# A change to a kernel

A Trainium2 kernel in raw Bass. Each change is traced through the code before it is run; then its result is given, and at the end why.

## The inputs

From the reference program:

~~~python
kernel_name = 'mk_sandwich_d2_jaxref_r8_8b0e7a'
~~~

The reference program's inputs, by name, type and shape:

~~~text
L0_attn_hidden_states: float32 [8, 256, 128]
L0_attn_Wq: float32 [128, 128]
L0_attn_bq: float32 [128]
L0_attn_Wqa: float32 [128, 16]
L0_attn_bqa: float32 [16]
L0_attn_Wk: float32 [128, 128]
L0_attn_bk: float32 [128]
L0_attn_Wka: float32 [128, 16]
L0_attn_bka: float32 [16]
L0_attn_Wt: float32 [128, 128]
L0_attn_bt: float32 [128]
L0_ffn_Wqkv: float32 [6, 128, 3072]
L0_ffn_q_scale: float32 [6, 64]
L0_ffn_k_scale: float32 [6, 64]
L0_ffn_Wo: float32 [6, 1024, 128]
L0_ffn_ln_g: float32 [6, 128]
L0_ffn_ln_b: float32 [6, 128]
L0_ffn_W1: float32 [6, 128, 682]
L0_ffn_b1: float32 [6, 682]
L0_ffn_W2: float32 [6, 341, 128]
L0_ffn_b2: float32 [6, 128]
L1_attn_W_left: float32 [256, 128]
L1_attn_conv_w: float32 [256, 1, 4]
L1_attn_conv_b: float32 [256]
L1_attn_W_delta: float32 [256, 256]
L1_attn_b_delta: float32 [256]
L1_attn_W_B: float32 [16, 256]
L1_attn_W_C: float32 [16, 256]
L1_attn_A_log: float32 [16]
L1_attn_W_right: float32 [256, 128]
L1_attn_ln_g: float32 [256]
L1_attn_ln_b: float32 [256]
L1_attn_W_out: float32 [128, 256]
L1_ffn_gate_w: float32 [128, 8]
L1_ffn_w1: float32 [8, 128, 512]
L1_ffn_w2: float32 [8, 512, 128]
~~~

## The kernel

This version passes the check below. Parts that the changes do not touch are left out, as marked.

~~~python
from contextlib import ExitStack
import numpy as np
import concourse.bass as bass
from concourse import mybir
F32 = mybir.dt.float32
ALU = mybir.AluOpType
ACT = mybir.ActivationFunctionType
AX = mybir.AxisListType
B, S, C = 8, 256, 128
T = B * S
CH = 512
NCH = T // CH
H0, DH0 = 16, 8
DEPTH, HEADS, DH, WIN = 6, 16, 64, 32
INNER = HEADS * DH
NP = HEADS // 2
UNIT = 512
NU = T // UNIT
# ... lines 19 to 26 left out
def view(buf, col, *pattern, p0=0, rows=128):
    a = buf[p0:p0 + rows, 0:1]
    return bass.AP(a.tensor, a.offset + col, [[a.ap[0][0], rows]] + [list(x) for x in pattern])
# ... lines 30 to 44 left out
    def sb(self, name, cols, rows=128):
        return self.mem.enter_context(self.nc.sbuf_tensor(name, [rows, cols], F32))
# ... lines 47 to 51 left out
class Norm:
# ... lines 53 to 70 left out
    def root(self, act, bank, eps, c):
        act.wait_ge(self.var, self.n + c + 1)
        act.activation(self.q[:, self.cols(c)], bank[:, :], ACT.Ln, bias=eps).then_inc(self.rs0, 1)
        act.wait_ge(self.rs0, self.n + c + 1)
        act.activation(self.q[:, self.cols(c)], self.q[:, self.cols(c)], ACT.Exp, scale=-0.5).then_inc(self.rs, 1)
    def scale(self, dve, dst, c):
        dve.wait_ge(self.cen, self.n + c + 1)
        dve.wait_ge(self.rs, self.n + c + 1)
        dve.tensor_tensor(dst[:, self.cols(c)], self.c[:, self.cols(c)], self.q[:, self.cols(c)], ALU.mult).then_inc(self.out, 1)
# ... lines 80 to 95 left out
    def vector_scale(self, dve, dst, add_to=None, added=None):
        for c in range(NCH):
            if add_to is not None and c:
                self.add(dve, dst, add_to, added, c - 1)
            self.scale(dve, dst, c)
# ... lines 101 to 103 left out
    for to, of in pairs:
        eng.dma_start(to, of).then_inc(sem, 16)
    return 16 * len(pairs)
def additive_attention(nc, io, x, con):
    scale = 1.0 / float(np.sqrt(DH0))
    with Pool(nc) as m:
# ... lines 110 to 116 left out
        sb = m.sb("a_sb", 2, rows=H0)
        rc, raw = m.sb("a_rcp", B), m.sb("a_raw", B)
# ... lines 119 to 161 left out
        def _(act):
# ... lines 163 to 171 left out
            for turn in range(2):
                for b in range(B):
                    if b % 2 == 0:
                        act.wait_ge(s_low, turn * NCH + b // 2 + 2)
                    act.activation(w[:, b * S:b * S + S], bank[b // 2][0:H0, (b % 2) * S:(b % 2) * S + S], ACT.Exp,
                                   scale=scale, bias=low[:, b:b + 1], accum_out=sm[:, b:b + 1]).then_inc(s_exp, 1)
            for b in range(B):
                if b % 2 == 0:
                    act.wait_ge(s_pooled, NCH + b // 2 + 1)
                act.activation(h[:, b * S:(b + 1) * S], q[:, b * S:(b + 1) * S], ACT.Copy,
                               scale=pool_k[:, b:b + 1]).then_inc(s_wv, 1)
            n2.scalar(act, bank, con.eps)
        @block.vector
        def _(dve):
# ... lines 186 to 188 left out
            dve.tensor_scalar(sb[:, :], sbias[:, :], scale, None, ALU.mult).then_inc(s_low, 1)
            dve.wait_ge(s_low, 1)
            for turn, (src, pooled) in enumerate(((q, pool_q), (k, pool_k))):
                for c in range(NCH):
# ... lines 193 to 196 left out
                    dve.tensor_scalar(mx[:, two], mx[:, two], sbias[:, turn:turn + 1], -scale, ALU.add,
                                      ALU.mult).then_inc(s_max, 1)
                    dve.wait_ge(s_max, 2 * n + 2)
                    dve.tensor_scalar(low[:, two], mx[:, two], sb[:, turn:turn + 1], None, ALU.add).then_inc(s_low, 1)
                for c in range(NCH):
# ... lines 202 to 205 left out
                        dve.wait_ge(s_q, c + 1)
                    dve.tensor_tensor(prod[:, a], bank[4 + c][:, :], src[:, a], ALU.mult).then_inc(s_prod, 1)
                    dve.wait_ge(s_prod, 3 * n + 2)
                    dve.tensor_reduce(raw[:, two], view(prod, c * CH, [S, 2], [1, S]), AX.X, ALU.add).then_inc(s_prod, 1)
                    dve.wait_ge(s_prod, 3 * n + 3)
                    dve.tensor_tensor(pooled[:, two], raw[:, two], rc[:, two], ALU.mult).then_inc(s_pooled, 1)
                    dve.wait_ge(s_pooled, n + 1)
                    if turn == 0:
                        dve.wait_ge(s_k, c + 1)
                        for b in (2 * c, 2 * c + 1):
                            dve.tensor_scalar(k[:, b * S:(b + 1) * S], k[:, b * S:(b + 1) * S], pool_q[:, b:b + 1],
                                              None, ALU.mult).then_inc(s_mqk, 1)
                dve.wait_ge(s_mqk, B)
            for c in range(NCH):
                dve.wait_ge(s_tmm, c + 1)
                dve.scalar_tensor_tensor(out=prod[:, c * CH:(c + 1) * CH], in0=bank[c][:, :], scalar=bias[:, 2:3],
                                         in1=q[:, c * CH:(c + 1) * CH], op0=ALU.add, op1=ALU.add).then_inc(s_y, 1)
            dve.wait_ge(s_y, NCH)
            n2.vector_centre(dve, bank, prod)
            n2.vector_scale(dve, h, x, s_x)
def need(eng, sem, value):
    if not isinstance(value, int) or value > 0:
        eng.wait_ge(sem, value)
def local_attention(nc, io, x, con):
    NI = DEPTH * NU
    LAST = NI - 1
    with Pool(nc) as m:
        YB = S + 1
        y = m.sb("y_t", B * YB)
        flat = m.sb("f_flat", T)
        ps = m.mem.enter_context(nc.psum_tensor("f_ps", [128, 8 * CH], F32))
        wq, wk, wv, wo = (m.sb(f"f_{n}", INNER) for n in ("wq", "wk", "wv", "wo"))
        w1, w2 = m.sb("f_w1", 2 * DI), m.sb("f_w2", 3 * C)
        cols = m.sb("f_cols", DEPTH * 13)
        fcol = m.sb("f_fcol", 9)
        base_c, base_s = m.sb("f_basec", 2 * S), m.sb("f_bases", 2 * S)
        tab_c, tab_s = m.sb("f_tabc", 2 * S), m.sb("f_tabs", 2 * S)
        same_head, ident = m.sb("f_same", C), m.sb("f_ident", C)
        mask, halves = m.sb("f_mask", 4 * 64), m.sb("f_halves", 2)
        maskb = m.mem.enter_context(nc.sbuf_tensor("f_maskb", [128, 4 * 64], mybir.dt.bfloat16))
        identb = m.mem.enter_context(nc.sbuf_tensor("f_identb", [128, C], mybir.dt.bfloat16))
# ... lines 247 to 253 stand in the diff
        mx, sm, rc = m.sb("f_max", 8), m.sb("f_sum", 8), m.sb("f_rcp", 8)
        ptz = m.sb("f_ptz", 8 * 96)
        o = m.sb("f_o", NP * UNIT)
        cen, sq2, xn = (m.sb(f"f_{n}", UNIT) for n in ("cen", "sq2", "xn"))
        gate, hid = m.sb("f_gate", 3 * UNIT), m.sb("f_hid", 3 * UNIT)
        sem = {n: m.sem("f_" + n) for n in (
            "const wv0 wv1 wqk0 wqk1 wo w1 w2 zero flat v_mm v a_mm raw sq n_mm ln rn shuf turned straight rot qk s_mm max "
            "shift exp sum rcp p t_mm ptz pv_mm o wo_mm y1 mean cen sq2 var ln2 rs2 scaled xn g_mm gelu h_mm hid "
            "w2_mm y2 fcol tab seen cross").split()}
        bank = lambda k, n=1: view(ps, k * CH, *([[CH, n]] if n > 1 else []), [1, CH])
        pair_of = lambda buf, col, p0=0, rows=128: view(buf, col, [S, 2], [1, S], p0=p0, rows=rows)
        shifted = lambda u: view(y, 2 * u * YB, [YB, 2], [1, S])
        tokens = lambda u, g: view(y, 2 * u * YB + g, [YB, 2], [1, S], p0=64 * g, rows=64)
        Y0, H0_, G0 = NU, 1, 1
        GBANK = (2, 0, 1)
        n2_out = o[:, T:2 * T]
        n2_bank = [bank(4 + c) for c in range(NCH)]
        added = m.sem("f_added")
        ended = lambda c: NI - NU + c + 1 + Y0
        def iterations(eng, slot, behind):
            for j in range(5, 8):
                slot(-1, NU - 1, j, False, True, False)
            for j in range(8):
                slot(0, 0, j, True, True, False)
            with eng.Fori(0, DEPTH - 1) as turn:
                for c in range(1, NU + 1):
                    for j in range(8):
                        slot(turn * NU + c, c % NU, j, True, True, True)
            for i in range(NI - NU + 1, LAST):
                for j in range(8):
                    slot(i, i % NU, j, True, True, True)
            for j in range(8):
                slot(LAST, NU - 1, j, True, False, True)
            for j in range(8):
                slot(NI, 0, j, False, False, True)
                behind(j)
        consts = [(cols[:, :], io["f_cols"]), (base_c[:, :], io["k_cos"]), (base_s[:, :], io["k_sin"]),
                  (same_head[:, :], io["k_same"]), (ident[:, :], io["k_ident"]), (mask[:, :], io["k_mask"]),
                  (halves[:, :], io["k_halves"])]
        n_const = 16 * len(consts)
        NL = NU * NP
        def load_in(sp, r, k):
            half = slice(k * CH, k * CH + CH)
            sp.dma_start(wq[:, half], io["f_wq"][r][:, half]).then_inc(sem[f"wqk{k}"], 16)
            sp.dma_start(wk[:, half], io["f_wk"][r][:, half]).then_inc(sem[f"wqk{k}"], 16)
            sp.dma_start(wv[:, half], io["f_wv"][r][:, half]).then_inc(sem[f"wv{k}"], 16)
        def load_out(sp, r):
            sp.dma_start(wo[:, :], io["f_wo"][r]).then_inc(sem["wo"], 16)
        def load_ffn(sp, r):
            sp.dma_start(w1[:, :], io["f_w1"][r]).then_inc(sem["w1"], 16)
            sp.dma_start(w2[:, :], io["f_w2"][r]).then_inc(sem["w2"], 16)
        def half_of(buf, g):
            a = buf[g:g + 1, 0:1]
            return bass.AP(a.tensor, a.offset, [[2 * a.ap[0][0], 64], [1, 2 * UNIT]])
        def swap(sp, n):
            need(sp, sem["raw"], n + 1)
# ... lines 310 to 325 stand in the diff
                if not first and n == 11:
                    need(sp, sem["h_mm"], r * NU * 3)
                    need(sp, sem["w2_mm"], r * NU)
                    load_ffn(sp, r)
                for k in range(2):
                    if more and n == NL - 5 + 4 * k:
                        need(sp, sem["a_mm"], r * NL + n + 1)
                        need(sp, sem["v_mm"], r * NL + n + 1)
                        load_in(sp, r + 1, k)
        n1 = Norm(m, con, "f_ln1", (o, o[:, T:2 * T]))
        n1_banks = [bank(k) for k in range(8)]
        n2 = Norm(m, con, "f_ln2", (v, v[:, T:2 * T]))
        body = ExitStack()
        block = body.enter_context(nc.Block())
        @block.sync
        def _(sp):
            load(sp, sem["const"], consts)
            load_in(sp, 0, 0)
            load_in(sp, 0, 1)
            load_out(sp, 0)
            load_ffn(sp, 0)
            layer(sp, 0, True, True)
            with sp.Fori(1, DEPTH - 1) as r:
                layer(sp, r, False, True)
            layer(sp, DEPTH - 1, False, False)
        @block.tensor
        def _(pe):
            def gather(sm_, value):
                if not isinstance(value, int) or value > 0:
                    pe.wait_ge(sm_, value)
                    pe.sem_inc(sem["seen"], 1)
            def values(i, m, q):
                need(pe, sem["y2"], i - NU + 1 + Y0)
                need(pe, sem[f"wv{q // 4}"], (i // NU) * 16 + 16)
                need(pe, sem["v"], i * 8 + q)
                if q == 0:
                    need(pe, sem["gelu"], i * 3 - 6 + 1 + G0)
                for b in range(2):
                    at = (2 * m + b) * YB + 64 * (q % 4)
                    mm = pe.matmul(view(ps, 2 * CH, [1, CH], p0=64 * b, rows=64), y[:, at:at + 64],
                                   wv[:, CH * (q // 4):CH * (q // 4) + CH], start=True, stop=True)
                mm.then_inc(sem["v_mm"], 1)
            def project(i, m, j):
                need(pe, sem["y2"], i - NU + 1 + Y0)
                need(pe, sem[f"wqk{j // 4}"], (i // NU) * 32 + 32)
                if j == 0:
                    need(pe, sem["gelu"], i * 3 - 6 + 3 + G0)
                need(pe, sem["ln"], i * 8 + j)
                pe.matmul(pair_of(ps, 0), wq[:, 128 * j:128 * j + 128], shifted(m), start=True, stop=True)
                pe.matmul(pair_of(ps, CH), wk[:, 128 * j:128 * j + 128], shifted(m), start=True,
# ... lines 376 to 381 stand in the diff
                            to = 64 * h if b == 0 else 64 - 64 * h
                            mm = pe.matmul(view(ps, CH * b + S * t, [1, S], p0=to, rows=64),
                                           same_head[64 * h:64 * h + 64, 64 * h:64 * h + 64],
                                           sq[64 * h:64 * h + 64, UNIT * t + S * b:UNIT * t + S * b + S], start=True, stop=True)
                mm.then_inc(sem["n_mm"], 1)
            def scores(i, j):
                gather(sem["qk"], i * 8 + j + 1)
                gather(sem["p"], i * 8 + j)
                if isinstance(i, int) and i + j == 0:
                    pe.wait_ge(sem["zero"], 2)
                    pe.sem_inc(sem["seen"], 1)
                t = qk[j % 2]
                for h in range(2):
                    pe.matmul(view(ps, (4 + h) * CH, [1, 256]), identb[:, :], maskb[:, :], start=True, stop=False,
                              skip_group_check=True)
                for w in range(UNIT // WIN):
                    for h in range(2):
                        keys = (view(t, KOFF + WIN * w, [-WIN, 2], [1, WIN], p0=64 * h, rows=64) if w % 2 == 0
                                else view(t, KOFF + WIN * (w - 1), [1, 2 * WIN], p0=64 * h, rows=64))
                        four, b = w // 4 % 2, w // 8
                        mm = pe.matmul(view(ps, (4 + h) * CH + (2 * four + b) * 64, [1, 64], p0=WIN * (w % 4), rows=WIN),
                                       t[64 * h:64 * h + 64, WIN * w:WIN * w + WIN], keys, start=False, stop=True,
                                       skip_group_check=True)
                mm.then_inc(sem["s_mm"], 1)
            def turn(i, j):
                need(pe, sem["p"], i * 8 + j + 1)
                need(pe, sem["ptz"], i * 8 + j)
                need(pe, sem["o"], i * 8 + j)
                for t in range(4):
                    mm = pe.transpose(view(ps, 6 * CH + 128 * t, [1, 128]), s[j % 2][:, 128 * t:128 * t + 128], ident[:, :])
                mm.then_inc(sem["t_mm"], 1)
            def mix(i, j):
                gather(sem["ptz"], i * 8 + j + 1)
                gather(sem["o"], i * 8 + j)
                if j % 4 == 0:
                    gather(sem["v"], i * 8 + j + 4)
                for p in range(4):
                    n = 96 if p < 3 else 64
                    for h in range(2):
                        for b in range(2):
                            mm = pe.matmul(view(ps, (6 + b) * CH + S * b + 64 * p, [1, n], p0=64 * h, rows=64),
                                           v[64 * b:64 * b + 64, p * INNER + 128 * j + 64 * h:p * INNER + 128 * j + 64 * h + 64],
# ... lines 424 to 426 left out
            def wo_part(i, lo, hi):
                need(pe, sem["o"], i * 8 + hi)
                if lo == 0:
                    need(pe, sem["wo"], (i // NU) * 16 + 16)
                    need(pe, sem["y2"], i + Y0)
                for j in range(lo, hi):
                    mm = pe.matmul(bank(3), wo[:, 128 * j:128 * j + 128], o[:, UNIT * j:UNIT * j + UNIT],
# ... lines 434 to 442 left out
            def gate_mm(i, f):
                if f == 0:
                    need(pe, sem["xn"], i + 1)
                    need(pe, sem["w1"], (i // NU) * 16 + 16)
# ... lines 447 to 455 left out
            def w2_mm(i):
                need(pe, sem["w2"], (i // NU) * 16 + 16)
                need(pe, sem["hid"], i * 3 + 3 + H0_)
                for f, (f0, n) in enumerate(FB):
                    mm = pe.matmul(bank(3), w2[0:n, f * C:f * C + C], hid[0:n, f * UNIT:f * UNIT + UNIT],
                                   start=(f == 0), stop=(f == 2))
                mm.then_inc(sem["w2_mm"], 1)
            def slot(i, m, j, run, more, before):
                k = i - 1
                has, u, a = (run, i, j + 2) if j < 6 else (more, i + 1, j - 6)
                had1, u1, b1 = (run, i, j - 1) if j >= 1 else (before, k, 7)
                had2, u2, b2 = (run, i, j - 2) if j >= 2 else (before, k, j + 6)
                mu, mk = (m if j < 6 else (m + 1) % NU), (m - 1) % NU
                if run:
                    scores(i, j)
                if before and j == 6:
                    need(pe, sem["ln"], i * 8 + 8 if run else 0)
# ... lines 473 to 476 left out
                if has:
# ... lines 478 to 486 left out
                if before and j == 3:
                    mean(k, mk)
                if before and j == 4:
                    variance(k)
                if before and j == 6:
                    hid_mm(k, 1)
                if before and j == 7:
                    w2_mm(k)
                if has:
                    norms(u, a)
                if had1:
                    turn(u1, b1)
                if before and j == 5:
                    if run:
                        need(pe, sem["v"], i * 8 + 8)
                    gate_mm(k, 0)
                    hid_mm(k, 0)
                if before and j == 6:
                    hid_mm(k, 2)
            n1.tensor(pe, con.ones, n1_banks, x)
            pe.wait_ge(sem["const"], n_const)
            pe.wait_ge(sem["zero"], 1)
            pe.wait_ge(n1.out, n1.n + NCH)
            def behind(j):
                if j == 6:
                    n2.var_mm(pe, con.ones, n2_bank[0], 0)
                if j == 7:
                    n2.var_mm(pe, con.ones, n2_bank[1], 1)
                for c in {2: range(3), 7: range(3, 4)}.get(j, ()):
                    pe.wait_ge(sem["flat"], c + 1)
                    n2.mean_mm(pe, con.ones, n2_bank[c], flat, c)
                if j == 7:
                    n2.var_mm(pe, con.ones, n2_bank[2], 2)
                    n2.var_mm(pe, con.ones, n2_bank[3], 3)
            iterations(pe, slot, behind)
        @block.scalar
        def _(act):
            def value_copy(i, q):
                need(act, sem["v_mm"], i * 8 + q + 1)
                if q % 4 == 0:
                    need(act, sem["pv_mm"], i * 8 - 4 + q)
                act.activation(view(v, INNER * (q % 4) + CH * (q // 4), [1, CH]), bank(2), ACT.Copy).then_inc(sem["v"], 1)
# ... lines 529 to 545 stand in the diff
                need(act, sem["pv_mm"], i * 8 + j)
                act.activation(view(ptz, 32, [96, 8], [1, 32]), view(ps, 6 * CH + 32, [64, 8], [1, 32]), ACT.Copy)
                act.activation(view(ptz, 0, [96, 8], [1, 32]), view(ps, 6 * CH, [64, 8], [1, 32]), ACT.Copy,
                               scale=halves[:, 0:1])
                act.activation(view(ptz, 64, [96, 7], [1, 32]), view(ps, 6 * CH + 64, [64, 7], [1, 32]), ACT.Copy,
                               scale=halves[:, 1:2]).then_inc(sem["ptz"], 1)
            def out_copy(i, j):
                need(act, sem["pv_mm"], i * 8 + j + 1)
                if j == 0:
                    need(act, sem["wo_mm"], i)
                act.activation(view(o, UNIT * j, [S, 2], [1, S]), view(ps, 6 * CH, [CH + S, 2], [1, S]),
                               ACT.Copy).then_inc(sem["o"], 1)
            def gelu(i, f):
                n = FB[f][1]
                need(act, sem["g_mm"], i * 3 + f + 1)
                act.activation(gate[0:n, f * UNIT:f * UNIT + UNIT], view(ps, GBANK[f] * CH, [1, CH], rows=n),
                               ACT.Gelu, bias=fcol[0:n, 5 + f:6 + f]).then_inc(sem["gelu"], 1)
            def slot(i, m, j, run, more, before):
                k = i - 1
                has, u, a = (run, i, j + 2) if j < 6 else (more, i + 1, j - 6)
                had1, u1, b1 = (run, i, j - 1) if j >= 1 else (before, k, 7)
                had2, u2, b2 = (run, i, j - 2) if j >= 2 else (before, k, j + 6)
                if j == 0 and m == 1:
                    nc.scalar.preload_act_table_set(ACT_SET)
                if before and j == 6:
                    gelu(k, 1)
                    gelu(k, 2)
                    nc.scalar.preload_act_table_set(ACT_SET)
                if before and j == 4:
                    need(act, sem["cen"], k + 1)
                    act.activation(sq2[:, :], cen[:, :], ACT.Square).then_inc(sem["sq2"], 1)
                if run:
                    need(act, sem["shift"], i * 8 + j + 1)
                    act.activation(view(ps, 4 * CH, [CH, 2], [1, S]), view(s[j % 2], 0, [S, 2], [1, S]),
                                   ACT.Exp, scale=8.0).then_inc(sem["exp"], 1)
                if had2 and j == 6:
                    out_copy(u2, b2)
                if has:
                    raw_copy(u, a)
                if had2 and j != 6:
                    out_copy(u2, b2)
                if has:
                    value_copy(u, a)
                if before and j == 4:
                    need(act, sem["var"], k + 1)
                    act.activation(sq2[:, :], bank(3), ACT.Ln, bias=con.eps).then_inc(sem["ln2"], 1)
                    need(act, sem["ln2"], k + 1)
                    act.activation(bank(3), sq2[:, :], ACT.Exp, scale=-0.5).then_inc(sem["rs2"], 1)
                if before and j == 5:
                    need(act, sem["scaled"], k + 1)
                    act.activation(xn[:, :], xn[:, :], ACT.Identity, scale=fcol[:, 0:1], bias=fcol[:, 1:2]).then_inc(sem["xn"], 1)
                if has:
                    inverse_norm(u, a)
                if had1:
                    spread(u1, b1)
                if before and j == 5:
                    gelu(k, 0)
            nc.scalar.preload_act_table_set(ACT_SET)
            n1.scalar(act, n1_banks, con.eps)
            act.wait_ge(sem["const"], n_const)
            def behind(j):
                if j == 5:
                    for c in range(3):
                        n2.square(act, c)
                if j == 6:
                    n2.root(act, n2_bank[0], con.eps, 0)
                if j == 7:
                    n2.root(act, n2_bank[1], con.eps, 1)
                    n2.square(act, 3)
                    n2.root(act, n2_bank[2], con.eps, 2)
                    n2.root(act, n2_bank[3], con.eps, 3)
# ... lines 617 to 636 stand in the diff
            def tables(i):
                need(dve, sem["straight"], i * 8)
                need(dve, sem["turned"], i * 8)
                for k in range(2):
                    for tab, base, n in ((tab_c, base_c, 0), (tab_s, base_s, 1)):
# ... lines 642 to 657 stand in the diff
                t = s[j % 2]
                need(dve, sem["s_mm"], i * 8 + j + 1)
                dve.tensor_reduce(view(mx, 0, [4, 2], [1, 4]), view(ps, 4 * CH, [CH, 2], [64, 4], [1, 64]), AX.X,
                                  ALU.max).then_inc(sem["max"], 1)
                need(dve, sem["max"], i * 8 + j + 1)
                need(dve, sem["t_mm"], i * 8 + j - 1)
# ... lines 664 to 675 stand in the diff
            def hidden(i, f):
                n = FB[f][1]
                need(dve, sem["h_mm"], i * 3 + f + 1)
                need(dve, sem["gelu"], i * 3 + f + 1 + G0)
                dve.scalar_tensor_tensor(out=hid[0:n, f * UNIT:f * UNIT + UNIT], in0=view(ps, 3 * CH, [1, CH], rows=n),
                                         scalar=fcol[0:n, 2 + f:3 + f], in1=gate[0:n, f * UNIT:f * UNIT + UNIT],
                                         op0=ALU.add, op1=ALU.mult).then_inc(sem["hid"], 1)
            def slot(i, m, j, run, more, before):
                k = i - 1
                has, u, a = (run, i, j + 2) if j < 6 else (more, i + 1, j - 6)
                next1, u1, a1 = (run, i, j + 1) if j < 7 else (more, i + 1, 0)
                mk = (m - 1) % NU
                if run:
                    soft_a(i, j)
                if before and j == 6:
# ... lines 691 to 702 stand in the diff
                    need(dve, sem["wo_mm"], k + 1)
                    for g in range(2):
                        ins = dve.tensor_tensor(tokens(mk, g), tokens(mk, g), pair_of(ps, 3 * CH, 64 * g, 64), ALU.add)
                    ins.then_inc(sem["y1"], 1)
                if before and j == 3:
                    need(dve, sem["gelu"], k * 3 + G0)
                    dve.tensor_scalar(fcol[:, :], cols[:, bass.ds((k // NU) * 13 + 4, 9)], 1.0, None, ALU.mult).then_inc(sem["fcol"], 1)
# ... lines 710 to 717 stand in the diff
                    dve.tensor_tensor(xn[:, :], cen[:, :], bank(3), ALU.mult).then_inc(sem["scaled"], 1)
                if before and j == 7:
                    need(dve, sem["w2_mm"], k + 1)
                    for g in range(2):
                        ins = dve.scalar_tensor_tensor(out=tokens(mk, g), in0=pair_of(ps, 3 * CH, 64 * g, 64),
                                                       scalar=fcol[64 * g:64 * g + 64, 8:9], in1=tokens(mk, g),
                                                       op0=ALU.add, op1=ALU.add)
                    ins.then_inc(sem["y2"], 1)
            dve.sem_inc(sem["y2"], Y0)
            dve.sem_inc(sem["hid"], H0_)
            dve.sem_inc(sem["gelu"], G0)
            dve.memset(view(y, 0, [YB, B], [1, 1], p0=64, rows=64), 0.0)
            for t in qk:
                mm = dve.memset(t[:, UNIT:KOFF], 0.0)
            mm.then_inc(sem["zero"], 1)
            n1.vector_centre(dve, n1_banks, x)
            for c in range(NCH):
                dve.wait_ge(n1.cen, n1.n + c + 1)
                dve.wait_ge(n1.rs, n1.n + c + 1)
                for g in range(2):
                    ins = dve.tensor_tensor(tokens(c, g), pair_of(n1.c, c * CH, 64 * g, 64),
                                            pair_of(n1.q, c * CH, 64 * g, 64), ALU.mult)
                ins.then_inc(n1.out, 1)
            dve.wait_ge(n1.out, n1.n + NCH)
            dve.wait_ge(sem["zero"], 1)
            dve.wait_ge(sem["const"], n_const)
            dve.tensor_copy(maskb[:, :], mask[:, :])
            dve.tensor_copy(identb[:, :], ident[:, :]).then_inc(sem["zero"], 1)
            def behind(j):
                for c in {1: range(3), 7: range(3, 4)}.get(j, ()):
                    dve.wait_ge(sem["y2"], ended(c))
                    for g in range(2):
                        ins = dve.tensor_scalar(pair_of(flat, c * CH, 64 * g, 64), tokens(c, g), 1.0, None, ALU.mult)
                    ins.then_inc(sem["flat"], 1)
                for c in {3: range(3), 7: range(3, 4)}.get(j, ()):
                    dve.wait_ge(sem["flat"], c + 1)
                    n2.centre(dve, n2_bank[c], flat, c)
                for c in range(NCH if j == 7 else 0):
                    n2.scale(dve, n2_out, c)
                    n2.add(dve, n2_out, x, added, c)
            iterations(dve, slot, behind)
        body.close()
def state_space(nc, io, x, con):
    BF16 = mybir.dt.bfloat16
    K = DN // 128
    with Pool(nc) as m:
        ps = m.mem.enter_context(nc.psum_tensor("s_ps", [128, 8 * CH], F32))
# ... lines 765 to 779 left out
        sem = {n: m.sem("s_" + n) for n in (
            "load pick left_mm left conv xl right_mm gate dpre_mm dpre dabs dexp dlog bc_mm bc split "
            "a_in a0 a1 a2 zero dx fin b_mm c_mm c_in decay drive scan prod acc gated mean cen sq var lv rstd nrm aff o_mm o").split()}
# ... lines 783 to 800 left out
        def _(pe):
# ... lines 802 to 857 left out
            pe.wait_ge(sem["split"], 12)
            spread(0, 0, 0)
            for b, (h, k) in enumerate(BLOCKS):
# ... lines 861 to 873 left out
                if b + 1 < len(BLOCKS):
                    if b == 1:
                        pe.wait_ge(sem["split"], 24)
# ... lines 877 to 903 left out
        def _(act):
# ... lines 905 to 935 left out
            act.activation(ae[:, :], ae[:, :], ACT.Exp, scale=-1.0).then_inc(sem["a1"], 1)
            act.wait_ge(sem["a1"], 1)
            act.activation(al[:, :], ae[:, :], ACT.Ln, bias=1.0).then_inc(sem["a2"], 1)
            def soft(h):
                for k in range(K):
                    a = slice(k * T + h * H, k * T + h * H + H)
                    act.wait_ge(sem["dabs"], 2 * K * (h + 1))
                    act.activation(left[:, a], left[:, a], ACT.Exp, scale=-1.0).then_inc(sem["dexp"], 1)
                    act.wait_ge(sem["dexp"], h * K + k + 1)
                    act.activation(left[:, a], left[:, a], ACT.Ln, bias=1.0).then_inc(sem["dlog"], 1)
# ... lines 946 to 951 left out
            def step(h, k, i, n, par):
                need(act, sem["scan"], i)
                act.activation(view(ps, DB * CH + 1, [S, B // 2], [1, S - 1]),
                               view(delta, k * T + h * H + 1, [S, B // 2], [1, S - 1]),
                               ACT.Exp, scale=aneg[:, bass.ds(n, 1)]).then_inc(sem["decay"], 1)
# ... lines 957 to 973 left out
            def affine(c):
                for k in range(K):
                    act.wait_ge(sem["nrm"], K * c + k + 1)
                    act.activation(ysum[:, part(k, c)], ysum[:, part(k, c)], ACT.Identity, scale=cols[:, 8 * k + 6:8 * k + 7],
                                   bias=cols[:, 8 * k + 7:8 * k + 8]).then_inc(sem["aff"], 1)
            for c in range(NCH):
                a = slice(c * CH, c * CH + CH)
                act.wait_ge(sem["var"], c + 1)
                act.activation(z[:, a], bank(c), ACT.Ln, bias=con.eps).then_inc(sem["lv"], 1)
                act.wait_ge(sem["lv"], c + 1)
                act.activation(z[:, a], z[:, a], ACT.Exp, scale=-0.5).then_inc(sem["rstd"], 1)
# ... lines 985 to 992 left out
        def _(pool):
            pool.wait_ge(sem["load"], n_load)
            pool.tensor_copy(pick[:, :], dx[0:96, :]).then_inc(sem["pick"], 1)
            def step(i, par):
# ... lines 997 to 999 left out
                pool.tensor_tensor(prod[par][:, :], st[par][:, :], cs[par][:, :], ALU.mult).then_inc(sem["prod"], 1)
# ... lines 1001 to 1006 left out
        def _(dve):
# ... lines 1008 to 1010 left out
            for c in range(NCH):
                for k in range(K):
# ... lines 1013 to 1015 left out
                    dve.tensor_scalar(delta[:, part(k, c)], left[:, part(k, c)], tap(3), tap(4), ALU.mult,
                                      ALU.add).then_inc(sem["conv"], 1)
                    for s in range(1, 4):
                        dve.wait_ge(sem["conv"], n + s)
                        dve.scalar_tensor_tensor(out=view(delta, at + s, [S, 2], [1, S - s]),
                                                 in0=view(left, at, [S, 2], [1, S - s]), scalar=tap(3 - s),
                                                 in1=view(delta, at + s, [S, 2], [1, S - s]),
                                                 op0=ALU.mult, op1=ALU.add).then_inc(sem["conv"], 1)
            def split(c):
                a, n = slice(c * CH, c * CH + CH), 6 * c
                dve.wait_ge(sem["bc"], c + 1)
                dve.tensor_copy(parts[0:32, a], bc[:, a]).then_inc(sem["split"], 1)
                dve.wait_ge(sem["split"], n + 1)
                dve.tensor_tensor(res[:, a], bc[:, a], parts[0:32, a], ALU.subtract).then_inc(sem["split"], 1)
                dve.wait_ge(sem["split"], n + 2)
                dve.tensor_copy(bc_part[:, a], res[:, a]).then_inc(sem["split"], 1)
                dve.wait_ge(sem["split"], n + 3)
                dve.tensor_tensor(bc[:, a], res[:, a], bc_part[:, a], ALU.subtract).then_inc(sem["split"], 1)
                dve.tensor_copy(parts[32:64, a], bc_part[:, a]).then_inc(sem["split"], 1)
                dve.wait_ge(sem["split"], n + 4)
                dve.tensor_copy(parts[64:96, a], bc[:, a]).then_inc(sem["split"], 1)
            split(0)
            split(1)
# ... lines 1039 to 1043 left out
            dve.tensor_scalar(aneg[:, :], aneg[:, :], -1.0, None, ALU.mult).then_inc(sem["a_in"], 1)
            dve.wait_ge(sem["pick"], 1)
            def drives(h):
                for k in range(K):
# ... lines 1048 to 1055 left out
                    dve.tensor_tensor(dx[:, a], delta[:, a], xl[:, a], ALU.mult).then_inc(sem["dx"], 1)
                dve.wait_ge(sem["dx"], 3 * K * (h + 1))
            drives(0)
            split(2)
# ... lines 1060 to 1062 left out
            def drive(h, k, i, par):
                dve.wait_ge(sem["b_mm"], i + 1)
                need(dve, sem["prod"], i - 1)
                dve.tensor_tensor(st[par][:, :], dx[:, k * T + h * H:k * T + h * H + H], view(ps, BB * CH, [1, H]),
                                  ALU.mult).then_inc(sem["drive"], 1)
            def scan(i, par):
                dve.wait_ge(sem["drive"], i + 1)
                dve.wait_ge(sem["decay"], i + 1)
                dve.tensor_tensor_scan(st[par][:, :], view(ps, DB * CH, [1, H]), st[par][:, :], 0.0, ALU.mult,
                                       ALU.add).then_inc(sem["scan"], 1)
            def gated(b):
# ... lines 1074 to 1076 left out
                dve.tensor_tensor(ysum[:, a], gate[:, a], view(ps, YB * CH, [1, H]), ALU.mult).then_inc(sem["gated"], 1)
# ... lines 1078 to 1081 left out
            for b, (h, k) in enumerate(BLOCKS):
# ... lines 1083 to 1093 left out
                if b == 0:
                    split(3)
# ... lines 1096 to 1102 left out
            for c in range(NCH):
                dve.wait_ge(sem["rstd"], c + 1)
                for k in range(K):
                    dve.wait_ge(sem["sq"], K * c + k + 1)
                    dve.tensor_tensor(ysum[:, part(k, c)], ysum[:, part(k, c)], z[:, c * CH:c * CH + CH], ALU.mult).then_inc(sem["nrm"], 1)
# ... lines 1108 to 1110 left out
def experts(nc, io, x, con):
    BE, HB = B * E8, HID // 128
    with Pool(nc) as m:
        ps = m.mem.enter_context(nc.psum_tensor("e_ps", [128, 8 * CH], F32))
# ... lines 1115 to 1129 left out
        names = ("score max sub exp sum rcp prob zn_mm zn row_mm row top strike mark count slot back_mm sn hot gather xin "
                 "weigh turn_mm back h_mm h y_mm y out_mm out").split()
        sem = {n: m.sem("e_" + n) for n in names}
# ... lines 1133 to 1152 left out
        def _(pe):
# ... lines 1154 to 1173 left out
            def gather(g):
                pe.wait_ge(sem["hot"], 2 * g + 2)
                for b in (2 * g, 2 * g + 1):
                    if b == 0:
                        pe.wait_ge(sem["zn"], 4)
                    if b >= 2:
                        pe.wait_ge(sem["xin"], b - 1)
                    for half in range(2):
                        t = 2 * b + half
                        at = half * 1024 + (b % 2) * CH
                        mm = pe.matmul(bank(b % 2), zn[:, 128 * t:128 * t + 128], hot[g % 2][:, at:at + CH],
                                       start=(half == 0), stop=(half == 1))
                    mm.then_inc(sem["gather"], 1)
# ... lines 1187 to 1196 left out
            gather(0)
            for g in range(4):
                if g < 3:
                    gather(g + 1)
# ... lines 1201 to 1232 left out
        def _(act):
# ... lines 1234 to 1236 left out
            act.activation(pn[:, :], pn[:, :], ACT.Exp).then_inc(sem["exp"], 1)
# ... lines 1238 to 1245 left out
            for g in range(4):
                for b in (2 * g, 2 * g + 1):
                    act.wait_ge(sem["gather"], b + 1)
# ... lines 1249 to 1265 left out
        def _(pool):
            for g in range(4):
                for half in range(2):
# ... lines 1269 to 1271 left out
                    pool.tensor_tensor(view(hotp[g % 2], half * 1024, [CAP, 16], [1, CAP]),
                                       view(hot[g % 2], half * 1024, [CAP, 16], [1, CAP]),
                                       view(pn, half * BE + 2 * g * E8, [1, 16], [0, CAP]), ALU.mult).then_inc(sem["weigh"], 1)
        @block.vector
        def _(dve):
# ... lines 1277 to 1291 left out
            dve.tensor_tensor(p3, p3, view(rc, 0, [1, 16], [0, E8]), ALU.mult).then_inc(sem["prob"], 1)
# ... lines 1293 to 1305 left out
            dve.tensor_tensor(slot[:, :], slot[:, :], mark[:, :], ALU.mult).then_inc(sem["slot"], 1)
# ... lines 1307 to 1312 left out
            for g in range(4):
                for half in range(2):
                    if g >= 2:
                        dve.wait_ge(sem["gather"], 2 * (g - 1))
# ... lines 1317 to 1320 left out
            with dve.Fori(0, E8 // 2) as g:
                for b in range(2):
                    dve.wait_ge(sem["y_mm"], g * 2 + b + 3)
                    for r in range(2):
                        ins = dve.tensor_scalar(yout[64 * b:64 * b + 64, bass.ds(g * 1024 + r * CH, CH)],
                                                view(ps, (4 + b) * CH, [1, CH], p0=64 * r, rows=64), 1.0, None, ALU.mult)
# ... lines 1327 to 1335 left out
        def sb(name, cols, rows=128):
            return ctx.enter_context(nc.sbuf_tensor(name, [rows, cols], F32))
# ... lines 1338 to 1369 left out
def constants():
# ... lines 1371 to 1385 left out
    for name, t in (("k_cos", np.cos(freqs)), ("k_sin", np.sin(freqs) * sign)):
        qk = np.concatenate([(t * xscale).T[order], (t * (f(1.0) / xscale)).T[order]], 1)
        k[name] = np.ascontiguousarray(np.tile(qk, (2, 1)).astype(f))
# ... lines 1389 to 1391 left out
    seen = np.where(own, c % WIN <= i, c % WIN >= i)
    first = seen & (own | (np.arange(128)[:, None] >= WIN))
    k["k_mask"] = np.concatenate([np.where(z, f(0), f(NEG)) for z in (first, first, seen, seen)], 1)
# ... lines 1395 to 1454 left out
~~~

## The check

Each version is built for the chip and then run in the instruction-level simulator with its race detector on. The run must end, and the outputs must be finite and agree with the reference within bounds. A version can fail by a data race, a semaphore race, a deadlock, NaN or inf, wrong values, a read of memory that it has not written, or a refusal by the build. The simulator fills memory that was never written with NaN and refuses most reads of bytes that still belong to an earlier tile. The race detector takes semaphore waits and drains, with what follows from them, as order. Queue order serves between TensorE's matmuls and transposes, except in the row-tile case below; on another engine it does not order a compute instruction's write after an earlier compute instruction's read, whatever the distance. It also counts as data races, when nothing orders them, two engines on one PSUM bank and 32-partition quadrant, reads included; two matmuls from different row tiles of one tiling mode into one bank and quadrant; and two Pool instructions in which different Q7 cores both read or both write the same 16 partitions, the cores being counted from each operand's start partition. A wait on an engine's compute instruction covers its earlier compute instructions. Most reads of SBUF or PSUM bytes last written under another tensor's name are refused, padding included.

## Change 1, to the kernel above

~~~diff
--- before.py
+++ after.py
@@ -247,7 +247,7 @@
         v = m.sb("f_v", 8 * CH)
         raw, sq, shuf = (m.sb(f"f_{n}", 2 * UNIT) for n in ("raw", "sq", "shuf"))
         rot = [m.sb(f"f_rot{b}", 2 * UNIT) for b in range(2)]
-        rn = m.sb("f_rn", 4 * UNIT)
+        rn = [m.sb(f"f_rn{b}", 4 * UNIT) for b in range(2)]
         KOFF = UNIT + WIN
         qk = [m.sb(f"f_qk{b}", KOFF + UNIT) for b in range(2)]
         s = [m.sb(f"f_s{b}", UNIT) for b in range(2)]
@@ -310,16 +310,17 @@
             need(sp, sem["rot"], n)
             for g in range(2):
                 sp.dma_start(half_of(shuf, g), half_of(raw, 1 - g)).then_inc(sem["shuf"], 16)
-        def cross(sp, n):
+        def cross(sp, n, c):
             need(sp, sem["rn"], n + 1)
-            need(sp, sem["qk"], n)
+            need(sp, sem["qk"], n - 1)
+            t = rn[c % 2]
             for g in range(2):
-                sp.dma_start(view(rn, S, [UNIT, 2], [1, S], p0=64 * g, rows=64),
-                             view(rn, 2 * UNIT, [UNIT, 2], [1, S], p0=64 - 64 * g, rows=64)).then_inc(sem["cross"], 16)
+                sp.dma_start(view(t, S, [UNIT, 2], [1, S], p0=64 * g, rows=64),
+                             view(t, 2 * UNIT, [UNIT, 2], [1, S], p0=64 - 64 * g, rows=64)).then_inc(sem["cross"], 16)
         def layer(sp, r, first, more):
             for n in range(NL):
                 swap(sp, r * NL + n)
-                cross(sp, r * NL + n)
+                cross(sp, r * NL + n, n)
                 if not first and n == 6:
                     need(sp, sem["wo_mm"], r * NU)
                     load_out(sp, r)
@@ -376,6 +377,7 @@
                           stop=True).then_inc(sem["a_mm"], 1)
             def norms(i, j):
                 gather(sem["sq"], i * 8 + j + 1)
+                gather(sem["straight"], i * 8 + j + 1)
                 for t in range(2):
                     for b in range(2):
                         for h in range(2):
@@ -529,17 +531,17 @@
             def raw_copy(i, j):
                 need(act, sem["a_mm"], i * 8 + j + 1)
                 need(act, sem["shuf"], (i * 8 + j) * 32)
-                need(act, sem["straight"], i * 8 + j)
                 act.activation(view(raw, 0, [UNIT, 2], [1, UNIT]), bank(0, 2), ACT.Copy).then_inc(sem["raw"], 1)
                 need(act, sem["raw"], i * 8 + j + 1)
                 need(act, sem["n_mm"], i * 8 + j)
                 act.activation(sq[:, :], raw[:, :], ACT.Square).then_inc(sem["sq"], 1)
             def inverse_norm(i, j):
                 need(act, sem["n_mm"], i * 8 + j + 1)
-                need(act, sem["qk"], i * 8 + j)
-                act.activation(view(rn, 0, [UNIT, 4], [1, S]), view(ps, 0, [S, 4], [1, S]), ACT.Ln, scale=float(2.0 ** 20)).then_inc(sem["ln"], 1)
+                need(act, sem["qk"], i * 8 + j - 1)
+                t = rn[j % 2]
+                act.activation(view(t, 0, [UNIT, 4], [1, S]), view(ps, 0, [S, 4], [1, S]), ACT.Ln, scale=float(2.0 ** 20)).then_inc(sem["ln"], 1)
                 need(act, sem["ln"], i * 8 + j + 1)
-                act.activation(view(rn, 0, [UNIT, 4], [1, S]), view(rn, 0, [UNIT, 4], [1, S]), ACT.Exp, scale=-0.5,
+                act.activation(view(t, 0, [UNIT, 4], [1, S]), view(t, 0, [UNIT, 4], [1, S]), ACT.Exp, scale=-0.5,
                                bias=con.lift).then_inc(sem["rn"], 1)
             def spread(i, j):
                 need(act, sem["t_mm"], i * 8 + j + 1)
@@ -617,20 +619,19 @@
             iterations(act, slot, behind)
         @block.gpsimd
         def _(pool):
-            def straight(i, j):
-                need(pool, sem["raw"], i * 8 + j + 1)
+            def turned(i, j):
+                need(pool, sem["shuf"], (i * 8 + j + 1) * 32)
                 need(pool, sem["tab"], i // NU + 1)
-                need(pool, sem["qk"], i * 8 + j - 1)
+                pool.tensor_tensor(view(shuf, 0, [S, 4], [1, S]), view(shuf, 0, [S, 4], [1, S]),
+                                   view(tab_s, 0, [S, 2], [0, 2], [1, S]), ALU.mult).then_inc(sem["turned"], 1)
+                need(pool, sem["turned"], i * 8 + j + 1)
+                need(pool, sem["straight"], i * 8 + j + 1)
                 t = rot[j % 2]
-                pool.tensor_tensor(view(t, 0, [S, 4], [1, S]), view(raw, 0, [S, 4], [1, S]),
-                                   view(tab_c, 0, [S, 2], [0, 2], [1, S]), ALU.mult).then_inc(sem["straight"], 1)
-                need(pool, sem["straight"], i * 8 + j + 1)
-                need(pool, sem["turned"], i * 8 + j + 1)
                 pool.tensor_tensor(t[:, :], t[:, :], shuf[:, :], ALU.add).then_inc(sem["rot"], 1)
             def slot(i, m, j, run, more, before):
                 has, u, a = (run, i, j + 2) if j < 6 else (more, i + 1, j - 6)
                 if has:
-                    straight(u, a)
+                    turned(u, a)
             iterations(pool, slot, lambda j: None)
         @block.vector
         def _(dve):
@@ -642,16 +643,17 @@
                         ins = dve.tensor_scalar(tab[:, k * S:k * S + S], base[:, k * S:k * S + S],
                                                 cols[:, bass.ds((i // NU) * 13 + (2 * k + n), 1)], None, ALU.mult)
                 ins.then_inc(sem["tab"], 1)
-            def rotate(i, j):
-                need(dve, sem["shuf"], (i * 8 + j + 1) * 32)
+            def straight(i, j):
+                need(dve, sem["raw"], i * 8 + j + 1)
                 need(dve, sem["tab"], i // NU + 1)
-                dve.tensor_tensor(view(shuf, 0, [S, 4], [1, S]), view(shuf, 0, [S, 4], [1, S]),
-                                  view(tab_s, 0, [S, 2], [0, 2], [1, S]), ALU.mult).then_inc(sem["turned"], 1)
+                need(dve, sem["qk"], i * 8 + j - 1)
+                dve.tensor_tensor(view(rot[j % 2], 0, [S, 4], [1, S]), view(ps, 0, [S, 4], [1, S]),
+                                  view(tab_c, 0, [S, 2], [0, 2], [1, S]), ALU.mult).then_inc(sem["straight"], 1)
             def normalise(i, j):
                 need(dve, sem["rot"], i * 8 + j + 1)
                 need(dve, sem["rn"], i * 8 + j + 1)
                 need(dve, sem["cross"], (i * 8 + j + 1) * 32)
-                dve.scalar_tensor_tensor(out=view(qk[j % 2], 0, [KOFF, 2], [1, UNIT]), in0=view(rn, 0, [UNIT, 2], [1, UNIT]),
+                dve.scalar_tensor_tensor(out=view(qk[j % 2], 0, [KOFF, 2], [1, UNIT]), in0=view(rn[j % 2], 0, [UNIT, 2], [1, UNIT]),
                                          scalar=1e12, in1=view(rot[j % 2], 0, [UNIT, 2], [1, UNIT]),
                                          op0=ALU.min, op1=ALU.mult).then_inc(sem["qk"], 1)
             def soft_a(i, j):
@@ -664,12 +666,13 @@
                 dve.tensor_tensor(view(t, 0, [S, 2], [64, 4], [1, 64]), view(ps, 4 * CH, [CH, 2], [64, 4], [1, 64]),
                                   view(mx, 0, [4, 2], [1, 4], [0, 64]), ALU.subtract).then_inc(sem["shift"], 1)
             def soft_b(i, j):
-                t = s[j % 2]
                 need(dve, sem["exp"], i * 8 + j + 1)
                 dve.tensor_reduce(view(sm, 0, [4, 2], [1, 4]), view(ps, 4 * CH, [CH, 2], [64, 4], [1, 64]), AX.X,
                                   ALU.add).then_inc(sem["sum"], 1)
                 need(dve, sem["sum"], i * 8 + j + 1)
                 dve.reciprocal(rc[:, :], sm[:, :]).then_inc(sem["rcp"], 1)
+            def soft_c(i, j):
+                t = s[j % 2]
                 need(dve, sem["rcp"], i * 8 + j + 1)
                 dve.tensor_tensor(view(t, 0, [S, 2], [64, 4], [1, 64]), view(ps, 4 * CH, [CH, 2], [64, 4], [1, 64]),
                                   view(rc, 0, [4, 2], [1, 4], [0, 64]), ALU.mult).then_inc(sem["p"], 1)
@@ -691,12 +694,16 @@
                     hidden(k, 0)
                 if before and j == 7:
                     hidden(k, 2)
+                if j == 6 and more and m == NU - 1:
+                    tables(i + 1)
                 if run:
                     soft_b(i, j)
+                if has:
+                    straight(u, a)
+                if run:
+                    soft_c(i, j)
                 if next1:
                     normalise(u1, a1)
-                if j == 6 and more and m == NU - 1:
-                    tables(i + 1)
                 if before and j == 6:
                     hidden(k, 1)
                 if before and j == 2:
@@ -710,8 +717,6 @@
                     need(dve, sem["mean"], k + 1)
                     need(dve, sem["y1"], k + 1)
                     dve.tensor_tensor(pair_of(cen, 0), shifted(mk), pair_of(ps, 3 * CH), ALU.subtract).then_inc(sem["cen"], 1)
-                if has:
-                    rotate(u, a)
                 if before and j == 4:
                     need(dve, sem["rs2"], k + 1)
                     need(dve, sem["fcol"], k + 1)
~~~

### Trace

1. Hunks in diff order.
- `rn` becomes a list of two buffers of 4*UNIT columns.
- `cross` takes a parity `c`, uses `rn[c % 2]`, and its `qk` wait drops from `n` to `n - 1`. `layer` passes `n`.
- `norms` gains `gather(sem["straight"], i * 8 + j + 1)`.
- `raw_copy` loses its `straight` wait; `inverse_norm` uses `rn[j % 2]` and waits `qk` at `i * 8 + j - 1`.
- Pool: `straight` becomes `turned`, multiplying `shuf` by `tab_s` and then adding into `rot`.
- DVE: `rotate` becomes `straight`, reading PSUM banks 0 and 1 instead of `raw`. `normalise` reads `rn[j % 2]`.
- `soft_b` is split into `soft_b` and `soft_c`; `straight` stands between them; `tables` moves before `soft_b`; the `rotate` call goes.

2. Space. `rn` grows by 2048 columns, 8 KiB per partition. The visible buffers of this function come to about 149 KiB with it, and the outer total is not printed. The growth is small against roughly 208 KiB usable, so no refusal is visible here.

3. The new DVE operand. `in0=view(ps, 0, [S, 4], [1, S])` covers columns 0 to 1023, banks 0 and 1. It is one PSUM input beside an SBUF table, and the Trainium skill's PSUM page allows VectorE one PSUM tensor input. The layout matches the old `raw`, since `raw_copy` copied `bank(0, 2)` straight to columns 0 to 1023. The values are unchanged.

4. Does anyone touch banks 0 and 1 during that read? ACT's reading `raw_copy` is done, because `straight` waits `need(dve, sem["raw"], i * 8 + j + 1)`. PE's next writer of these banks is `norms(i, j)`, held by the new gather on `straight`. `project` of the next pair waits on `ln`, which follows `n_mm`, which follows `norms`. In slot 6 PE waits `ln` at `i * 8 + 8` ahead of omitted lines that may hold later `gate_mm` calls; the visible order covers `straight(i, 7)`. The bank question is closed by the gather line.

5. Does `raw` still have its write protection? Its readers are now the `swap` DMA and `Square`. `raw_copy` waits `shuf` at 32 per trip. `Square` of trip n-1 precedes `norms(n-1)` through `sq`, then `ln`, then `project(n)` and `a_mm`. Dropping the `straight` wait is therefore sound.

6. `rot` and `shuf`. `straight(n)` waits `qk` at n-1, so `normalise(n-2)` has read `rot[n % 2]`, and that one had waited for Pool's add. Pool waits `shuf`, then `turned`, then `straight`, then adds. `swap(n)` waits `rot` at n, so the add of n-1 has finished reading `shuf`. Each buffer has one owner at a time.

7. Tables and start. In the prologue, slot(-1, NU-1, 6) calls `tables(0)` with waits of zero and then `straight(0, 0)`, whose `tab` wait is 1, so the table exists. For the middle, with m = 3 and j = 6, `tables(i + 1)` waits `straight` and `turned` at (i+1)*8. `straight(i, 7)` stood in slot 5, and `turned(i, 7)` needs `raw(i, 7)`, its DMA, Pool's add of `(i, 6)` and the old tables. With the old position `straight(i+1, 0)` would have waited on a later instruction of its own queue; the moved line prevents that. At LAST `more` is false and no table is made.

8. Is there a cycle from `norms` waiting on DVE? `straight(n)` in slot n-2 follows `soft_b(n-2)`, which needs `exp(n-2)` from ACT, which needs `shift(n-2)`, which needs `scores(n-2)`, issued first in PE's slot. `raw_copy(n)` needs `project(n)`, placed by the slot before `norms`. `cross(n-1)` needs `rn(n-1)` from slot n-3. No cycle appears among the printed lines.

9. `rn` data. `inverse_norm(n)` writes `rn[n % 2]` after `qk` reaches n-1, so `normalise(n-2)` has read that buffer, and it had waited for `cross(n-2)`. The parity `n % 2` in `cross` equals `j % 2`, since 8 and NL are even. Buffer reuse is sound if the `cross` wait means what it says.

10. So does the `cross` wait still mean that? Both DMAs of every trip post on one semaphore: `.then_inc(sem["cross"], 16)`. `normalise(n)` waits `(n + 1) * 32`. Before the change, `cross(n)` waited `qk` at n, so `normalise(n-1)` was done, hence all 32n increments had arrived before new DMAs went out. Now it waits `qk` at n-1, which covers only `normalise(n-2)`.
Take n = 11. `cross(10)` is issued, and its completion should raise the count from 320 to 352. `cross(11)` needs `rn` at 12 and `qk` at 10, that is `normalise(9)`. `normalise(10)` waits `cross` at 352. If `cross(11)` is out while `cross(10)` is in flight, four DMAs can add 64, and any 32 of those increments meet 352.

11. Can another path order `cross(11)` behind `cross(10)`? Its other wait is `rn(11)`, which needs `n_mm(11)`, which needs `sq(11)` and `straight(11)`. On DVE, slot 9 runs `soft_b(9)`, `straight(11)`, `soft_c(9)`, `normalise(10)`; so `straight(11)` comes before the instruction that waits for `cross(10)`. PE's slot 9 begins with `scores(9)`, needing `qk` at 10 only. `swap(11)` on SP needs `raw(11)` and `rot(10)`; Pool's add of 10 does not touch `rn`. ACT's Exp in that slot needs `shift(9)`. None of these waits for `cross(10)`.

12. Does SP's queue order supply it? The Trainium skill's DMA page says completion is not FIFO per issuing engine, and that two DMAs in flight sharing a semaphore can let a wait pass before the earlier has landed. SP's order therefore does not close it. The consequence is that `normalise(10)` could read `rn[0]` columns 256 to 511 and 768 to 1023 before the transfer lands. Compare `swap`, where `rot` at n still forces the earlier `shuf` count to be consumed.

13. Remaining place: `soft_c` only delays `p`, and `scores(i, j+1)` and `turn` wait on `p` as before.

14. Weighing. Banks, tables, `rot` and `raw` hold. The fault met is the `cross` semaphore: the loosened `qk` wait in `cross` lets increments of trip n stand in for those of trip n-1 at `normalise(n-1)`. A data race on `rn` is the same fault seen from the bytes, but the wait with interchangeable increments should be named first. The forecast is a semaphore race; the doubt is whether the detector treats the two trips' DMAs as overlapping.

Verdict before the run: it fails with a semaphore race (chance of passing: 14 in 100).

### Result

The version failed with a semaphore race.

~~~text
SemaphoreRace: SP (I-560) increments semaphore 178:f_cross from 32 to 48 and is not ordered after DVE (I-10002)'s wait for it >= 32, which can be met by SP (I-553) (incremented it to 16), SP (I-554) (incremented it to 32) and also by SP (I-554) (incremented it to 32) and this update: on hardware the wait may pass after either.
~~~

## Trying a fix

Step 10 found this fault. The message shows its first case: DVE (I-10002) is `normalise(0)`, waiting for 32; SP (I-553) and (I-554) are the DMAs of `cross(0)`, and SP (I-560) belongs to `cross(1)`. A repair must order `cross(n)` after the increments of `cross(n-1)`.

~~~diff
--- before.py
+++ after.py
@@ -314,4 +314,5 @@
             need(sp, sem["rn"], n + 1)
             need(sp, sem["qk"], n - 1)
+            need(sp, sem["cross"], n * 32)
             t = rn[c % 2]
             for g in range(2):
~~~

Only 32n increments precede trip n, so SP's wait for n * 32 means that both earlier DMAs have landed. The new increments then follow those that `normalise(n - 1)` counts, without waiting for that instruction. Trip 0 skips the wait, and every later one waits for DMAs already issued, so no cycle arises. `shuf` keeps its order through `rot`. The remaining risk is a hidden fault around `straight` or the left-out PE lines; the printed waits cover the visible cases. Chance of passing: 87 in 100.

The patched version passed the check.

The run confirms that the patched version passes the check, though it was not run on a chip. The patch cures the fault and keeps the two `rn` buffers and the looser `qk` wait. It gives up overlap between neighbouring `cross` transfers, and SP's later `swap` queues behind the wait. "A repair must order `cross(n)` after the increments of `cross(n-1)`" is too strong: a semaphore per parity, at `cross` and `normalise`, would also serve.

## Why change 1 failed

An increment that a wait did not count is safe when it is ordered after the wait, or after the increments that the wait counted. The Trainium skill's DMA page gives the ground: completion is not FIFO per issuing engine. Before the change, `qk` at n in `cross` meant that `normalise` of trip n-1 had passed its wait.

By that page a chip could be harmed: `normalise` could read stale `rn` columns (not run).

The trace in hindsight. Step 10 decided it, and step 11 shut the other paths. Step 10's worked case, `cross(11)` against `normalise(10)` at 352, recounts correctly as 11 * 32, but the report came at the first chance, where the `qk` wait vanishes.

The result settles the doubt in step 14: the checker does treat the two trips as unordered. Step 2's 149 KiB rests on `DI`, whose value is left out, and step 4 leaned partly on unseen lines around slot 6. Step 3 quotes an `in0=` that the new `tensor_tensor` call does not have; its operand is positional. Step 11 says that `scores(9)` needs `qk` at 10 only, but it also gathers `p` at 9; `soft_c(8)` meets that without `cross(10)`, so the finding stands. The stale read of step 12 is the same fault; the patched version lacks it, since a trip's DMAs go out only when the previous trip's have landed.

To carry over. When double-buffering loosens the wait before a DMA by one trip, check whether the completion semaphore is still shared by both trips in flight. If so, the consumer's count can be met by the later trip, however sound the buffer parity is, unless the later trip's increments are ordered after the consumer's wait or after the increments which that wait counts.
